# A change to a kernel

A Trainium2 kernel in raw Bass. Each change is traced through the code before it is run; then its result is given, and at the end why.

## The inputs

From the reference program:

~~~python
kernel_name = 'mk_gnn_preln_d1_gnn_r8_93fdd7'
_drawn_inputs = setup_inputs
def setup_inputs(seed: int=0):
    np.random.seed(seed)
    _w = jnp.asarray
    def _rec_inputs():
        import jax
        import jax.numpy as jnp
        _gk = jax.random.key(seed)
        x = -0.000202 + 1 * jax.random.normal(jax.random.fold_in(_gk, 1), (6250, 128), jnp.float32)
        _s = jax.random.randint(jax.random.fold_in(_gk, 2), (100000,), 0, 6250, jnp.int32)
        _d = jax.random.randint(jax.random.fold_in(_gk, 3), (100000,), 0, 6250, jnp.int32)
        _loop = jnp.arange(6250, dtype=jnp.int32)
        src = jnp.concatenate([_s, _d, _loop])
        dst = jnp.concatenate([_d, _s, _loop])
        _o = jnp.argsort(dst, stable=True)
        src = src[_o]
        dst = dst[_o]
        edge_type_3 = jax.random.randint(jax.random.fold_in(_gk, 12), (206250,), 0, 3, jnp.int32)
        node_type_3 = jax.random.randint(jax.random.fold_in(_gk, 13), (6250,), 0, 3, jnp.int32)
        return (x, src, dst, edge_type_3, node_type_3)
    x, src, dst, edge_type_3, node_type_3 = _rec_inputs()
    def _L0_gnn_setup():
        import jax, jax.numpy as jnp
        import numpy as np
        N_NODES = 6250
        N_EDGES = 100000
        D = 128
        T = 3
        NODE_IN = D + T * D
        key = jax.random.key(seed)
        ks = jax.random.split(key, 8)
        scale = 0.05
        return {'node_feature': jax.random.normal(ks[0], (N_NODES, D), jnp.float32), 'W_e': jax.random.normal(ks[1], (T, D, D), jnp.float32) * scale, 'b_e': jnp.zeros((T, D), jnp.float32), 'W_n': jax.random.normal(ks[2], (T, D, NODE_IN), jnp.float32) * scale, 'b_n': jnp.zeros((T, D), jnp.float32), 'edge_src': jax.random.randint(ks[3], (N_EDGES,), 0, N_NODES, jnp.int32), 'edge_dst': jax.random.randint(ks[4], (N_EDGES,), 0, N_NODES, jnp.int32), 'edge_type': jax.random.randint(ks[5], (N_EDGES,), 0, T, jnp.int32), 'node_type': jax.random.randint(ks[6], (N_NODES,), 0, T, jnp.int32)}
    _L0_gnn_all = _L0_gnn_setup()
    _L0_gnn_in = {k: v for k, v in _L0_gnn_all.items() if k in ('W_e', 'b_e', 'W_n', 'b_n')}
    del _L0_gnn_all
    return {'x': x, 'src': src, 'dst': dst, 'edge_type_3': edge_type_3, 'node_type_3': node_type_3, 'L0_gnn_W_e': _L0_gnn_in['W_e'], 'L0_gnn_b_e': _L0_gnn_in['b_e'], 'L0_gnn_W_n': _L0_gnn_in['W_n'], 'L0_gnn_b_n': _L0_gnn_in['b_n']}
def setup_inputs(seed=0):
    import zlib
    import numpy as np
    out = dict(_drawn_inputs(seed))
    spreads = {'L0_gnn_b_e': (0.0, 0.1), 'L0_gnn_b_n': (0.0, 0.1)}
    factors = {}
    for name, (base, spread) in spreads.items():
        noise = np.random.default_rng([zlib.crc32(name.encode()), seed]).standard_normal(out[name].shape)
        drawn = base * np.exp(spread * noise) if base else spread * noise
        out[name] = jnp.asarray(drawn.astype(out[name].dtype))
    for name, factor in factors.items():
        out[name] = (out[name] * factor).astype(out[name].dtype)
    return out
~~~

## The kernel

This version passes the check below. Parts that the changes do not touch are left out, as marked.

~~~python
import concourse.bass as bass
from concourse import mybir
from contextlib import ExitStack
F32 = mybir.dt.float32
I32 = mybir.dt.int32
BF16 = mybir.dt.bfloat16
F16 = mybir.dt.float16
I16 = mybir.dt.int16
ALU = mybir.AluOpType
ACT = mybir.ActivationFunctionType
AX_X = mybir.AxisListType.X
P = 128
T = 3
EPS = 1e-5
TPG = 4
GE = TPG * P
UN = 4
HN = 8
MN = 8
CHUNKS = (8, 24)
XB = 4
DEVIATE = (6, 23)
FAR = 1 << 20
PAD_SRC = 2666666
PAD_TYPE = -T * PAD_SRC
BATCHES = 26
BW = 2
WT = 15
WE = WT * P
LEAD = 12
SLOTS = 5
OFF = (0, 3, 9, 11)
WID = (8, 8, 7, 9)
WS = 9
MID = 9
WG = 20
D_OFF = (0, 4, 9, 13, 17, 21, 25, 29, 33, 36, 40, 44, 47, 51, 55)
D_WID = (9, 9, 7, 7, 7, 7, 6, 6, 6, 8, 8, 7, 9, 9, 9)
D_WS = 9
D_MID = 27
D_AT = (0, 7, 12)
ROUND = 12582912.0
SL = 64
CUT = (0, 10, 20, 29, 39, 47, 56, 64)
UNITS = ((0, 1), (2, 3), (4, 5, 6))
OWN = ((0, 1, 2, 3), (5, 6, 7, 8), (10, 11, 12, 13, 14))
CROSS = (4, 9)
BG = BW * len(UNITS)
HALF = 64
LEFT = 16
HB = 49
HOTS = 3
WIDE = 8
WAKE = 10
MC = 7
SLOPE = 15.5
SLACK = 64
AHEAD = 72
UNIT = 2.0 ** 24
LANE = (1.0, 16.0, 256.0)
FIELD = (0x00F, 0x0F0, 0x700)
DIGS = 4
RING_S = 6
RING_D = 6
def build(nc, x, src, dst, etype, ntype, w_e, b_e, w_n, b_n, out):
    N, D = x.shape
    E = src.shape[0]
    NB = -(-N // P)
    NF = N // P
    NR = N - NF * P
    NR16 = NR // 16 * 16
    G = -(-E // GE)
    GF = E // GE
    ER = E - GF * GE
    TD = T * D
    NW = BATCHES * BW
    E0 = E - NW * WE
    LR = LEAD + NW
    GD = -(-E0 // GE)
    NS = GD
    SF = E0 // GE
    SR = E0 - SF * GE
    PIECES = len(CUT) - 1
    NQ = T * BATCHES
    NP = D // P + T
    PW = 3 * D + 2
    BP = T * MC
    SB_ = 2
    GB = SB_ + 1
    ES = SB_ * GE
    WC = (WT + 1) // 2
    EW = ES + WC * P
    JT = HB * D_WS
    COUNT = (P, GD - P)
    assert D == P and NR and ER and GF == G - 1 and NB == MC * 7 and NB == HB
    assert SF == GD - 1 and SR and LR <= HALF and LR % 16 == 0 and BW * SL <= 128 and max(D_WID) == D_WS and WT % 2 == 1
    assert HB * max(z - a for a, z in zip(CUT, CUT[1:])) <= 512 and CUT[-1] == SL
    assert EW % 4 == 0 and OFF[-1] + WS == WG and D_OFF[-1] + D_WS == SL and JT < 2048
    assert BW * WE * LANE[-1] < UNIT and SLOPE * G * 1.0 <= N and P < GD <= 2 * P
    table = nc.dram_tensor("message_table", [NB * P, TD], F32, kind="Internal").ap()
    table_rows = table.rearrange("n (t d) -> (n t) d", t=T)
    own_hT = nc.dram_tensor("own_hT", [NB, D, P], F32, kind="Internal").ap()
    D0, D1 = 1, NS - 7
    def group_at(s):
        return NS - 1 - s
    PART = [(b, t) for t in range(T) for b in range(2)] + [(b, t) for b in range(2, BATCHES) for t in range(T)]
    Q_OF = {part: q for q, part in enumerate(PART)}
    DENSE = [("build", k) for k in range(BG)]
# ... lines 109 to 116 left out
    SPLIT = (-1, -1, -1, 0, 0, 1, 1, 2, 3, 3, 4, 5, 5, 6, 7, 7, 8, 9, 9, 10, 11)
    FIRST_USE = {Q_OF[0, m // MC] * MC + m % MC: m for m in range(BP)}
    def splits_at(s):
        return [m for m in range(BP) if SPLIT[m] == s]
    EARLY = BG
    SIZE = {"prod": 3, "finish": 9}
    BUILD_SIZE = (2, 2, 3)
    def size(piece):
        kind, i = piece
        return BUILD_SIZE[i % 3] if kind == "build" else SIZE[kind]
# ... lines 127 to 140 left out
    def reach_s(g):
        return (SLOPE * g - SLACK - MID) // P, (SLOPE * g + AHEAD + WG - 1) // P
    def reach_d(w):
        first = SLOPE / TPG * (E0 // P + w * WT)
        return (first - SLACK - D_MID) // P, (first + AHEAD + SL - 1) // P
    def touches(g, i):
        return reach_s(g)[0] <= i <= reach_s(g)[1]
    def wide_touches(w, i):
        return reach_d(w)[0] <= i <= reach_d(w)[1]
# ... lines 150 to 162 left out
    HAND = dealt([])
    for _ in range(6):
        HAND = dealt([f + 1 for f in plan(HAND)[4]])
    PROD_STEP, LAST, READY, ORDER, FIN = plan(HAND)
    def pieces(s):
        return HAND.get(s, [])
    LATE = [j for j in range(NB) if FIN[j] > LAST[NQ - 2] + 2]
    SECOND = LATE[1::2]
    def bank_last(j):
        return max([k for k in range(j) if (k in SECOND) == (j in SECOND)], default=None)
    STEPS = FIN[-1] + 3
    BLOCK_AT = {i: FIN[j] for j, i in enumerate(ORDER)}
    def gone(i, s):
        return i < 0 or i >= NB or BLOCK_AT[i] <= s - 2
    def finished(s):
        return len([f for f in FIN if f <= s - 2])
    def ring_bases():
        base, at, moves, top = int(reach_s(group_at(0))[1]) - RING_S + 1, {}, {}, int(reach_s(group_at(0))[1])
        for s in range(NS):
            low, high = (max(int(v), 0) for v in reach_s(group_at(s)))
            while gone(top, s) and top > high:
                top -= 1
            if low < base:
                new = top - RING_S + 1
                assert new <= low and new < base, (s, low, top, base)
                moves[s] = (base, new, [(i - base, i - new) for i in range(top, base - 1, -1)], (0, base - new))
                base = new
            assert high < base + RING_S
            at[s] = base
        return at, moves
    def wide_bases():
        base, at, moves, first, seen = int(reach_d(0)[0]), {}, {}, int(reach_d(0)[0]), 0
        for b in range(BATCHES):
            s = LAST[Q_OF[b, 0]] + 2
            low, high = int(reach_d(b * BW)[0]), int(reach_d(b * BW + BW - 1)[1])
            while gone(first, s) and first < low:
                first += 1
            if high >= base + RING_D:
# ... lines 201 to 207 left out
    BASE_S, MOVES_S = ring_bases()
    BASE_D, MOVES_D = wide_bases()
    assert not {0, 1} & set(MOVES_D)
    MOVED_AT = sorted([(s, "s", s) for s in MOVES_S] + [(LAST[Q_OF[b, 0]] + 2, "d", b) for b in MOVES_D])
    ADD_S, ADD_D, THROUGH, MOVED = [], [], [], {}
    n = 0
    for s in range(STEPS):
# ... lines 215 to 225 left out
        if s < NS:
            n += 1
            ADD_S.append(n)
        THROUGH.append(n)
    def places(j):
        i, step, out, wait = ORDER[j], FIN[j] + 1, [], THROUGH[READY[ORDER[j]]]
        moved = [(kind, k) for s, kind, k in MOVED_AT if s <= step]
        if any(touches(g, i) for g in range(NS)):
            out.append(("s", i - BASE_S[min(step, NS - 1)]))
        if any(wide_touches(w, i) for w in range(NW)):
            out.append(("d", i - BASE_D[max(b for b in range(BATCHES) if b == 0 or LAST[Q_OF[b, 0]] + 2 <= step)]))
        return out, max([wait] + [MOVED[m] for m in moved])
    def sums_of(s):
        return [q for q in range(NQ) if LAST[q] + 1 == s]
    def turns_of(s):
        return [q for q in range(NQ) if LAST[q] + 1 == s]
    def adds_of(s):
        return [q for q in range(NQ) if LAST[q] + 2 == s]
    def fin_at(s):
        return [j for j in range(NB) if FIN[j] == s]
    SWITCH = min(p for p in range(NQ * MC) if PROD_STEP[p] >= SPLIT[-1] + 3)
    def slot_of(p):
        return p % 2 if p < SWITCH else p % DIGS
    SLOT_USER = [max([o for o in range(max(p - 2 * DIGS, 0), p) if slot_of(o) == slot_of(p)], default=None)
                 for p in range(NQ * MC)]
    LEFT_OVER, COMING = {}, {}
# ... lines 252 to 262 left out
    CHECK = LAST[NQ - 1] + 2
    with ExitStack() as ctx:
        def sb(name, shape, dt=F32):
            return ctx.enter_context(nc.sbuf_tensor(name, shape, dt))
        def sem(name):
            return ctx.enter_context(nc.semaphore(name))
        ring_s = sb("ring_s", [P, T, LEFT + RING_S * P])
        ring_d = sb("ring_d", [P, T, RING_D * P])
        ring = {"s": ring_s[:, :, LEFT:], "d": ring_d[:, :, :]}
        mem = sb("mem", [P, T * NB * PW // 2])
        planes = mem[:, :].bitcast(BF16).rearrange("p (t h w) -> p t h w", t=T, h=NB)
        raw = mem[:, :].rearrange("p (t h w) -> p t h w", t=T, h=NB)[:, :, :, D // 2:D // 2 + D]
        def chunk(m):
            return m // MC, slice(m % MC * MC, (m % MC + 1) * MC)
# ... lines 277 to 279 left out
        def prep(a, k):
            return a[:, k * EW:(k + 1) * EW]
        def near(a):
            return a[:, 0:ES].rearrange("p (b j) -> p b j", b=SB_)
        def far(a):
            return a[:, ES:EW]
        FW = EW - ES
        SPARE_AT = EW + 4 * FW
        EDGES_AT = SPARE_AT + 7 * TD + 8 * P
# ... lines 289 to 297 left out
        AB = HB * BW * SL
        KEPT = [u for own in OWN for u in own]
        JW = HB * sum(D_WID[u] for u in KEPT)
        JAT = {u: HB * sum(D_WID[v] for v in KEPT if v < u) for u in KEPT}
        JB = max(AB, NB * D)
        arena = sb("arena", [P, JB + -(-JW // 2)])
        counts = [arena[:, a * AB // 2:(a + 1) * AB // 2].bitcast(I16).rearrange("p (h c) -> p h c", h=HB)
                  for a in range(2)]
        jhot = arena[:, JB:].bitcast(BF16)
        xb = arena[:, 0:NB * D]
        wn_raw = arena[:, NB * D:NB * D + T * NP * D].rearrange("p (t i) -> p t i", t=T)
        lhot = sb("lhot", [P, len(KEPT), P], BF16)
        jmid = {u: sb(f"jmid{u}", [P, 1, HB * D_WID[u]], BF16) for u in CROSS}
        lmid = {u: sb(f"lmid{u}", [P, 1, P], BF16) for u in CROSS}
        onehot = sb("onehot", [P, 4, TPG, T * WS])
        iota_c = sb("iota_c", [P, 1])
        iota_j = sb("iota_j", [P, HB * D_WS], F16)
        iota_l = sb("iota_l", [P, P], F16)
        ident = sb("ident", [P, P])
# ... lines 317 to 338 left out
        consts_at = 7 * TD + 6 * P
        off_v = spare[:, consts_at:consts_at + WC]
        wid_v = spare[:, consts_at + WC:consts_at + 2 * WC]
        upper = spare[:, consts_at + 2 * WC:consts_at + 2 * WC + 1]
        firsts = spare[:, consts_at + 2 * WC + 1:consts_at + 2 * WC + 4]
        fields = sb("fields", [P, DIGS * MC * P // 2])
        dig = fields[:, :].bitcast(I16).rearrange("p (s h c) -> p s h c", s=DIGS, h=MC)
        dig_f = fields[:, :].bitcast(F16).rearrange("p (s h c) -> p s h c", s=DIGS, h=MC)
        weT = fields[:, 0:TD]
        be_all = fields[:, TD:TD + TD // 2].bitcast(BF16)
        wnT = sb("wnT", [P, NP, TD])
        bn_all = sb("bn_all", [P, TD], BF16)
        ones = sb("ones", [P, P], BF16)
        pick = sb("pick", [3, 2])
        ntT = sb("ntT", [P, NB])
        mask = sb("mask", [P, T, NB])
        stats = sb("stats", [P, 4, 6])
        mv = sb("mv", [P, NB, 2])
        std = sb("std", [P, NB])
        rstd = sb("rstd", [P, NB])
        nbias = sb("nbias", [P, NB])
        eps = sb("eps", [P, 1])
        zero = sb("zero", [P, 1])
        warm = sb("warm", [P, 1])
        work = mem[:, EDGES_AT + 5 * EW:EDGES_AT + 5 * EW + 4 * TD + 12 * D]
        msg = work[:, 0:4 * TD].rearrange("p (s t) -> p s t", s=4)
        more = rows[:, SB_:SLOTS, :, :].rearrange("p s u d -> p (s u d)")
        def msg_at(i):
            s = i % MN
            return msg[:, s, :] if s < UN else more[:, (s - UN) * TD:(s - UN + 1) * TD]
        h = work[:, 4 * TD:4 * TD + 4 * D].rearrange("p (s d) -> p s d", s=4)
        hT = work[:, 4 * TD + 4 * D:4 * TD + 12 * D].rearrange("p (s d) -> p s d", s=HN)
        own = sb("own", [P, 8 * D])
        xr = own[:, 0:4 * D].rearrange("p (s d) -> p s d", s=4)
        hT_own = own[:, 4 * D:8 * D].rearrange("p (s d) -> p s d", s=4)
        rest_of = [m[:, 0:MC * D].rearrange("p (h d) -> p h d", h=MC) for m in (fields[:, MC * D:], own)]
        fb_h_own = fields[:, 0:D]
        fb_hT_own = fields[:, D:2 * D]
        slots = sb("slots", [BW * SL, 2, D])
        seen = mv[:, :, :].rearrange("p h k -> p (h k)")[:, 0:NQ]
        seen_all = sb("seen_all", [BW * SL, 1])
        seen_ok = sb("seen_ok", [1, 2])
        ps = [ctx.enter_context(nc.psum_tensor(f"ps{i}", [P, 512], F32)) for i in range(8)]
        psT = ps[0:2]
        psH = [ps[2], ps[3], ps[6], ps[7]]
        psE = ps[4:6]
        psS = ps[0]
        psI = ps[1]
        psB = ps[2:5]
        psQ = ps[5:7]
        psF = ps[7]
        def sums_bank(j):
            return psQ[(NQ - 2) % 2] if j in SECOND else psF
        edges_in = sem("edges_in")
        x_in = [sem(f"x_in{i}") for i in range(3)]
        we_in = sem("we_in")
        wn_in = sem("wn_in")
        bias_in = sem("bias_in")
        small_in = sem("small_in")
        zeroed = sem("zeroed")
        consts = sem("consts")
        windows = sem("windows")
        lead_ok = sem("lead_ok")
        ident_ok = sem("ident_ok")
        types_ok = sem("types_ok")
        bias_ok = sem("bias_ok")
        pads = sem("pads")
        xpad = sem("xpad")
        dv = sem("dv")
        w_t = sem("w_t")
        w_c = sem("w_c")
        stat = sem("stat")
        var_ok = sem("var_ok")
        std_ok = sem("std_ok")
        norm_ok = sem("norm_ok")
        idx_ok = sem("idx_ok")
        key_ok = sem("key_ok")
        jkey_ok = sem("jkey_ok")
        low_ok = sem("low_ok")
        turn_t = sem("turn_t")
        turn_a = sem("turn_a")
        turn_d = sem("turn_d")
        ok_all = sem("ok_all")
        ctl_ok = sem("ctl_ok")
        acc_zero = sem("acc_zero")
        h_ok = sem("h_ok")
        h_t = sem("h_t")
        hT_ok = sem("hT_ok")
        tab_mm = sem("tab_mm")
        tab_msg = [sem(f"tab_msg{i}") for i in range(UN)]
        tab_out = [sem(f"tab_out{i}") for i in range(MN)]
        landed = [sem(f"landed{i}") for i in range(SLOTS)]
        hot_ok = sem("hot_ok")
        grp_mm = sem("grp_mm")
        acc_add = sem("acc_add")
        m_in = [sem(f"m_in{i}") for i in range(MC)]
        m_top = sem("m_top")
        m_rest = sem("m_rest")
        m_mid = sem("m_mid")
        m_low = sem("m_low")
# ... lines 439 to 442 left out
        d_build = sem("d_build")
        d_count = sem("d_count")
        d_prod = sem("d_prod")
        d_sum = sem("d_sum")
# ... lines 447 to 477 left out
        ROWS_OUT = [16 * len(range(s, NB, MN)) for s in range(MN)]
        SETS = "AAAAAADDDADAADADA"
        IDX, LOW, KEY, PAIR, OK, TYP = 4, 6, 7, 9, 15, 16
        TURN_AT = (22, 24, 26, 28, 30, 32, 34, 36, 41, 42, 43, 44, 45, 46, 47)
        SHARED = 35
        ZEROED = [(one, t, a) for one in (ring_s, ring_d) for t in range(T) for a in range(0, one.shape[2], GE)]
        EDGE_LOADS = 3 * 6 + 4
        G16 = (SF - P) // 16 * 16
        CUTS = (0,) + CHUNKS + (NB,)
        X_PARTS = -(-(NF - CHUNKS[1]) // XB)
        def blk(i):
            return slice(i * D, (i + 1) * D)
        def act_has(i):
            return i % 2 == 0 or i < SHARED
        def wide_keys(to, m):
            n = 2 * TPG
            b = (m - PAIR) // 3
            return (to[:, :, b * n:(b + 1) * n].rearrange("p w (c h) -> p c h w", h=2),
                    psE[m % 2][:, :].rearrange("p (c h w) -> p c h w", h=2, w=HALF)[:, :, :, LEAD:LR])
        def bank_of(i, p):
            return i // 3 * PIECES + p
        def set_sem(m):
            e = SETS[m]
            return turn_a if e == "A" else turn_d, SETS[:m + 1].count(e)
        block = ctx.enter_context(nc.Block())
        @block.sync
        def _(sp):
            def load_x_rows(a, b, c):
                sp.dma_start(xb[:, a * D:b * D],
                             x[a * P:b * P, :].rearrange("(b p) d -> p b d", p=P)).then_inc(x_in[c], 16)
            arrays = ((e_src, src), (e_typ, etype), (e_dst, dst))
            def first_groups(to, e0):
                sp.dma_start(near(to)[0:P, 0, :], e0[0:P * GE]
                             .rearrange("(r j) -> r j", j=GE)).then_inc(edges_in, 16)
            def more_groups(to, e0):
                sp.dma_start(near(to)[0:G16, 1, :], e0[P * GE:(P + G16) * GE]
                             .rearrange("(r j) -> r j", j=GE)).then_inc(edges_in, 16)
            def last_groups(to, e0):
                sp.dma_start(near(to)[G16:SF - P, 1, :], e0[(P + G16) * GE:SF * GE]
                             .rearrange("(r j) -> r j", j=GE)).then_inc(edges_in, 16)
                sp.dma_start(near(to)[SF - P:GD - P, 1, 0:SR], e0[SF * GE:E0]
                             .rearrange("(r j) -> r j", r=1)).then_inc(edges_in, 16)
            def dense_tiles(e0):
                return e0[E0 - LEAD * WE:E].rearrange("(w u j) -> w u j", u=WT, j=P)
            def dense_rows(to, e0):
                here = far(to).rearrange("p (c j) -> p c j", j=P)
                for h in range(2):
                    sp.dma_start(here[h * HALF:h * HALF + LR, 0:WC - h, :],
                                 dense_tiles(e0)[:, h:WT:2, :]).then_inc(edges_in, 16)
# ... lines 527 to 558 left out
            def load_planes(m):
                if m >= MC:
                    sp.wait_ge(m_top, m - MC + 1)
                t, at = chunk(m)
                sp.dma_start(raw[:, t, at, :], table[at.start * P:at.stop * P, t * D:(t + 1) * D]
                             .rearrange("(h p) d -> p h d", p=P)).then_inc(m_in[m % MC], 16)
            def load_x(j):
                i = ORDER[j]
                if j >= 4:
                    sp.wait_ge(o_st[j % 4], 16 * (j // 4))
                n = min(P, N - i * P)
                sp.dma_start(xr[0:n, j % 4, :], x[i * P:i * P + n, :]).then_inc(x_ld[j % 4], 16)
                sp.dma_start(hT_own[:, j % 4, :], own_hT[i, :, :]).then_inc(hT_ld[j % 4], 16)
            def store(j):
                i = ORDER[j]
                sp.wait_ge(fin_ok, j + 1)
                n = min(P, N - i * P)
                sp.dma_start(out[i * P:i * P + n, :], xr[0:n, j % 4, :]).then_inc(o_st[j % 4], 16)
# ... lines 577 to 590 left out
        def _(pool):
# ... lines 592 to 602 left out
            pool.iota(bound[:, SB_:GB], [[0, 1]], base=E0 // P - LEAD * WT, channel_multiplier=WT,
                      allow_small_or_imprecise_dtypes=True).then_inc(consts, 1)
            pool.iota(iota_j[:, :], [[1, HB * D_WS]], base=1, channel_multiplier=0,
                      allow_small_or_imprecise_dtypes=True).then_inc(consts, 1)
            pool.iota(iota_l[:, :], [[1, P]], base=1, channel_multiplier=0,
# ... lines 608 to 646 left out
        def _(pe):
            n = [0]
            def weight(a):
                if n[0] >= 2:
                    pe.wait_ge(w_c, n[0] - 1)
                pe.transpose(psT[n[0] % 2][:, 0:P], a, ident[:, :]).then_inc(w_t, 1)
                n[0] += 1
            pe.wait_ge(consts, 6)
            for k in range(WAKE):
                pe.matmul(psE[k % 2][:, 0:HB * WIDE], iota_l[:, :], iota_j[:, 0:HB * WIDE], start=True, stop=True)
            pe.wait_ge(ident_ok, 1)
            pe.wait_ge(we_in, 16)
            for t in range(T):
                weight(we_raw[:, t, :])
            def tr(i):
                pe.wait_ge(h_ok, i + 1)
                pe.transpose(psT[i % 2][:, 0:P], h[:, i % UN, :], ident[:, :]).then_inc(h_t, 1)
            def mm(i):
# ... lines 665 to 675 left out
                pe.matmul(psH[s][:, 0:TD], hT[:, i % HN, :], weT[:, :], start=False, stop=True).then_inc(tab_mm, 1)
            def turn(m, n, cols):
                if m >= 2:
                    pe.wait_ge(*set_sem(m - 2))
                for u in range(n):
                    t = pe.transpose(psE[m % 2][:, u * P:(u + 1) * P], cols(u), ident[:, :])
                t.then_inc(turn_t, 1)
            def row(m, n, col):
                pe.wait_ge(*set_sem(m - 2))
                for b in range(n):
                    t = pe.matmul(psE[m % 2][0:1, b * P:(b + 1) * P], col(b), ident[:, :], start=True, stop=True)
                t.then_inc(turn_t, 1)
            def part(u):
                return slice(u * P, (u + 1) * P)
            pe.wait_ge(w_c, n[0])
            tr(0)
            for i in range(NB):
                if i + 1 < NB:
                    tr(i + 1)
                mm(i)
                if i in TURN_AT:
                    m = TURN_AT.index(i)
                    if m < IDX:
                        if m == 0:
                            pe.wait_ge(wn_in, 16)
                        turn(m, T, lambda t: wn_raw[:, t, m * D:(m + 1) * D])
                    elif m < LOW:
                        if m == IDX:
                            pe.wait_ge(idx_ok, 1)
                        turn(m, TPG, lambda u: e_idx[:, m - IDX, part(u)])
                    elif m < KEY:
                        pe.wait_ge(low_ok, 1)
                        row(m, GB, lambda b: lo[:, b:b + 1])
                    elif m < PAIR:
                        if m == KEY:
                            pe.wait_ge(key_ok, 1)
                        turn(m, TPG, lambda u: near(e_key)[:, m - KEY, part(u)])
                    else:
                        if m == PAIR:
                            pe.wait_ge(jkey_ok, 1)
                        b, a = divmod(m - PAIR, 3)
                        turn(m, TPG, lambda u: e_jlo[:, a, part(TPG * b + u)])
            pe.wait_ge(ok_all, 1)
            row(OK, 1, lambda b: all_ok[:, 0:1])
            pe.wait_ge(types_ok, 1)
            turn(TYP, 1, lambda t: nt_f)
            for k in range(UN):
                pe.wait_ge(tab_msg[k], len(range(k, NB, UN)))
            pe.wait_ge(*set_sem(OK))
            pe.wait_ge(*set_sem(TYP))
            def gathered(s):
                pe.wait_ge(landed[s % SLOTS], 16 * TPG * (s // SLOTS + 1))
                pe.wait_ge(hot_ok, s + 1)
                if s >= 1:
                    pe.wait_ge(acc_add, ADD_S[s - 1])
                to = psS[:, 0:T * WG].rearrange("p (t w) -> p t w", t=T)
                for u in range(TPG):
                    m = pe.matmul(to[:, :, OFF[u]:OFF[u] + WS], rows[:, s % SLOTS, u, :],
                                  onehot[:, s % 4, u, :].rearrange("p (t w) -> p t w", t=T),
                                  start=(u == 0), stop=(u == TPG - 1), skip_group_check=True)
                m.then_inc(grp_mm, 1)
            def hots(i, u):
                if u in CROSS:
                    return lmid[u][:, 0, :], jmid[u][:, 0, :]
                return lhot[:, KEPT.index(u), :], jhot[:, JAT[u]:JAT[u] + HB * D_WID[u]]
            def count(i):
                pe.wait_ge(dhot_ok, i + 1)
                for p in UNITS[i % 3]:
                    m = bank_of(i, p)
                    if m >= 3:
                        pe.wait_ge(d_count, m - 2)
                    low, high = CUT[p], CUT[p + 1]
                    tiles = [u for u in range(WT) if D_OFF[u] < high and D_OFF[u] + D_WID[u] > low]
                    for u in tiles:
                        a, z = max(D_OFF[u], low), min(D_OFF[u] + D_WID[u], high)
                        rows_hot, cols_hot = hots(i, u)
                        t = pe.matmul(psB[m % 3][:, HB * (a - low):HB * (z - low)], rows_hot,
                                      cols_hot[:, HB * (a - D_OFF[u]):HB * (z - D_OFF[u])],
                                      start=(u == tiles[0]), stop=(u == tiles[-1]), skip_group_check=True)
                    t.then_inc(d_build, 1)
            def product(i):
                q, c = divmod(i, MC)
                t = PART[q][1]
                if c == 0 and q >= 2:
                    pe.wait_ge(acc_add, ADD_D[q - 2])
                if i in FIRST_USE:
                    pe.wait_ge(m_low, FIRST_USE[i] + 1)
                pe.wait_ge(dig_ok, i + 1)
                for e in range(MC):
                    m = pe.matmul(psQ[q % 2][0:BW * SL, 0:3 * D + 1], dig_f[:, slot_of(i), e, :],
                                  planes[:, t, c * MC + e, 0:3 * D + 1], start=(c + e == 0),
                                  stop=(c == MC - 1 and e == MC - 1))
                m.then_inc(d_prod, 1)
            def turn_slots(q):
                pe.wait_ge(d_sum, q + 1)
                pe.transpose(psQ[q % 2][:, 3 * D:3 * D + BW * SL], slots[:, q % 2, :],
                             ident[0:BW * SL, 0:BW * SL]).then_inc(d_turn, 1)
            def finish(j):
                pe.wait_ge(hT_ld[j % 4], 16 * (j // 4 + 1))
                to = sums_bank(j)
                if bank_last(j) is not None:
                    pe.wait_ge(fin_ok, bank_last(j) + 1)
                if j in SECOND:
                    pe.wait_ge(acc_add, ADD_D[NQ - 2])
                pe.matmul(to[:, 0:TD], ones[:, :], bn_all[:, :], start=True, stop=False)
                pe.matmul(to[:, 0:TD], hT_own[:, j % 4, :], wnT[:, 0, :], start=False, stop=False)
                held, count = places(j)
                pe.wait_ge(acc_add, count)
                for k, (kind, at) in enumerate(held):
                    for t in range(T):
                        m = pe.matmul(to[:, 0:TD], ring[kind][:, t, at * P:(at + 1) * P], wnT[:, 1 + t, :],
                                      start=False, stop=(k == len(held) - 1 and t == T - 1))
                m.then_inc(fin_mm, 1)
            for kind, i in DENSE[0:EARLY]:
                count(i)
            for s in range(STEPS):
                if s < NS:
                    gathered(s)
                for j in fin_at(s - 1):
                    finish(j)
                for kind, i in pieces(s)[:2]:
                    if kind == "build":
                        count(i)
                    else:
                        product(i)
# ... lines 801 to 807 left out
                if s == CHECK + 1:
                    pe.wait_ge(d_count, BATCHES * BW * PIECES)
                    pe.wait_ge(seen_in, 1)
                    pe.matmul(psB[0][0:1, 0:P], seen_all[:, 0:1], ident[:, :], start=True, stop=True).then_inc(seen_t, 1)
            pe.wait_ge(ctl_ok, 1)
            rest = pe.value_load(flag[0:1, 0:1], min_val=0, max_val=1)
            with pe.If(rest > 0):
                turns = pe.alloc_register("turns")
                pe.reg_mov(turns, 16 * TPG)
                with pe.Fori(0, G) as r:
                    pe.wait_ge(fb_land, pe.snap(turns, min_val=1))
                    pe.reg_add(turns, turns, 16 * TPG)
                    with pe.Fori(0, NB) as k:
                        pe.wait_ge(fb_hot, r * NB + (k + 1))
                        for u in range(TPG):
                            m = pe.matmul(psS[:, 0:TD], rows[:, 0, u, :], fb_one[:, u, :],
                                          start=(u == 0), stop=(u == TPG - 1))
                        m.then_inc(fb_mm, 1)
# ... lines 826 to 836 left out
        def _(act):
# ... lines 838 to 844 left out
            def weight(o, a):
                act.wait_ge(w_t, n[0] + 1)
                act.copy(o, psT[n[0] % 2][:, 0:a]).then_inc(w_c, 1)
                n[0] += 1
            def deviations(c):
                a, b = CUTS[c], CUTS[c + 1]
                act.wait_ge(var_ok, c + 1)
                act.activation(std[:, a:b], mv[:, a:b, 1], ACT.Sqrt, bias=eps[:, 0:1]).then_inc(std_ok, 1)
            def norm(i):
                act.activation(h[:, i % UN, :], xb[:, blk(i)], ACT.Relu, scale=rstd[:, i:i + 1],
                               bias=nbias[:, i:i + 1]).then_inc(h_ok, 1)
            def copy_t(i):
                act.wait_ge(h_t, i + 1)
                if i >= HN:
                    act.wait_ge(tab_mm, i - HN + 1)
                    act.wait_ge(hT_out[i % HN], 16 * (i // HN))
                act.copy(hT[:, i % HN, :], psT[i % 2][:, 0:P]).then_inc(hT_ok, 1)
            def relu(i):
                act.wait_ge(tab_mm, i + 1)
                if i >= MN:
                    act.wait_ge(tab_out[i % MN], 16 * (i // MN))
                act.activation(msg_at(i), psH[i % UN][:, 0:TD], ACT.Relu).then_inc(tab_msg[i % UN], 1)
            def take(m):
                act.wait_ge(turn_t, m + 1)
                if m < IDX:
                    act.copy(wnT[:, m, :], psE[m % 2][:, 0:TD]).then_inc(turn_a, 1)
                    return
                if m < LOW:
                    b = m - IDX
                    act.copy(idx[:, b * P:b * P + COUNT[b], :].rearrange("p g u -> p u g"),
                             psE[m % 2][:, :].rearrange("p (u g) -> p u g", u=TPG)[:, :, 0:COUNT[b]]).then_inc(turn_a, 1)
                    return
                act.copy(*wide_keys(wkey if (m - PAIR) % 3 else jkey, m)).then_inc(turn_a, 1)
            act.wait_ge(zeroed, 2)
            act.activation(warm[:, :], eps[:, 0:1], ACT.Sqrt, bias=zero[:, 0:1])
            deviations(0)
            for t in range(T):
                weight(weT[:, t * D:(t + 1) * D], P)
            act.wait_ge(norm_ok, 1)
            norm(0)
            for i in range(NB):
                if i + 1 < NB:
                    if i + 1 in DEVIATE:
                        deviations(DEVIATE.index(i + 1) + 1)
                    if i + 1 in CHUNKS:
                        act.wait_ge(norm_ok, CHUNKS.index(i + 1) + 2)
                    norm(i + 1)
                copy_t(i)
                if i >= 1 and act_has(i - 1):
                    relu(i - 1)
                if i - 1 in TURN_AT and SETS[TURN_AT.index(i - 1)] == "A":
                    take(TURN_AT.index(i - 1))
            relu(NB - 1)
            act.wait_ge(turn_t, TYP + 1)
            act.copy(ntT[:, :], psE[TYP % 2][:, 0:NB]).then_inc(turn_a, 1)
            def counted(i):
                q, k = divmod(i, BG)
                if k == 0 and q >= 2:
                    act.wait_ge(dig_ok, (Q_OF[q - 2, T - 1] + 1) * MC)
                for p in UNITS[i % 3]:
                    m, n = bank_of(i, p), CUT[p + 1] - CUT[p]
                    a = k // 3 * SL + CUT[p]
                    act.wait_ge(d_build, m + 1)
                    act.copy(counts[q % 2][:, :, a:a + n],
                             psB[m % 3][:, 0:HB * n].rearrange("p (w h) -> p h w", w=n)).then_inc(d_count, 1)
            def plane_top(m):
                t, at = chunk(m)
                act.wait_ge(m_in[m % MC], 16 * (m // MC + 1))
                act.copy(planes[:, t, at, 0:D], raw[:, t, at, :]).then_inc(m_top, 1)
            def plane_mid(m):
                t, at = chunk(m)
                act.wait_ge(m_rest, m + 1)
                act.copy(planes[:, t, at, D:2 * D], rest_of[m % 2]).then_inc(m_mid, 1)
            for i in range(3):
                counted(i)
            plane_top(0)
            counted(3)
            plane_top(1)
            plane_mid(0)
            plane_top(2)
            counted(4)
            plane_mid(1)
            counted(5)
            plane_mid(2)
            act.wait_ge(turn_d, SETS[:OK + 1].count("D"))
            for s in range(STEPS):
                if s > 0:
                    for m in splits_at(s - 1):
                        plane_mid(m)
                for kind, i in pieces(s):
                    if kind == "build":
                        counted(i)
                for m in splits_at(s):
                    plane_top(m)
            act.wait_ge(ctl_ok, 1)
            rest = act.value_load(flag[0:1, 0:1], min_val=0, max_val=1)
            with act.If(rest > 0):
                act.wait_ge(d_prod, NQ * MC)
                for a in range(4):
                    act.wait_ge(o_st[a], 16 * len(range(a, NB, 4)))
                edges = (src, etype, dst)
                with act.Fori(0, GF) as r:
                    act.wait_ge(fb_free, r + 1)
                    for a in range(3):
                        act.dma_start(fb_raw[:, a, :].unsqueeze(1), edges[a][0:GF * GE].rearrange("(g p u) -> p g u", u=TPG, p=P)
                                      [:, bass.ds(r, 1), :]).then_inc(fb_in, 16)
                act.wait_ge(fb_free, GF + 2)
                for a in range(3):
                    m = ER // TPG
                    act.dma_start(fb_raw[0:m, a, :], edges[a][GF * GE:GF * GE + m * TPG]
                                  .rearrange("(p u) -> p u", u=TPG)).then_inc(fb_in, 16)
                    act.dma_start(fb_raw[m:m + 1, a, 0:ER % TPG], edges[a][GF * GE + m * TPG:E]
                                  .rearrange("(p u) -> p u", p=1)).then_inc(fb_in, 16)
                act.wait_ge(fb_add, G * NB)
                def again(i, n, at):
                    act.wait_ge(fb_row, i + 1)
                    act.dma_start(xr[0:n, 0, :], x[at, :]).then_inc(fb_x, 16)
                    act.wait_ge(fb_x, i * 16 + 16)
                    act.activation(fb_h_own, xr[:, 0, :], ACT.Relu, scale=rstd[:, bass.ds(i, 1)],
                                   bias=nbias[:, bass.ds(i, 1)]).then_inc(fb_h, 1)
                    act.copy(fb_stage[:, :, :], nodes[:, :, bass.ds(i * P, P)])
                    act.wait_ge(fb_t, i + 1)
                    act.copy(fb_hT_own, psF[:, TD:TD + P]).then_inc(fb_hT, 1)
                    act.wait_ge(fb_row, i + 2)
                    act.dma_start(out[at, :], xr[0:n, 0, :]).then_inc(fb_out, 16)
                    act.wait_ge(fb_out, i * 16 + 16)
# ... lines 971 to 974 left out
        def _(dve):
            c = [0]
            def link(ins):
                c[0] += 1
                ins.then_inc(dv, 1)
                dve.wait_ge(dv, c[0])
# ... lines 981 to 1002 left out
            link(dve.tensor_tensor(bound[:, SB_:GB], bound[:, SB_:GB], upper[:, :], ALU.subtract))
            def three_rows(b, to):
                part, top = bias_p, bias_h
                left = bias[b]
                for k in range(2):
                    link(dve.tensor_copy(top[:, k, :], left))
                    link(dve.scalar_tensor_tensor(out=part[:, k, :], in0=top[:, k, :], scalar=pick[:, k:k + 1], in1=left,
                                                  op0=ALU.mult, op1=ALU.add))
                    left = part[:, k, :]
                return dve.tensor_copy(to, left)
            def sums(i):
                dve.bn_stats(stats[:, i % 4, :], xb[:, blk(i)]).then_inc(stat, 1)
            def moments(i):
                dve.wait_ge(stat, i + 1)
                return dve.bn_aggr(mv[:, i, :], stats[:, i % 4, :])
            def chunk_stats(a, b, whole=True):
                sums(a)
                for i in range(a, b):
                    if i + 1 < b:
                        sums(i + 1)
                    m = moments(i)
                if whole:
                    m.then_inc(var_ok, 1)
            def inverses(k):
                a, b = CUTS[k], CUTS[k + 1]
                dve.wait_ge(std_ok, k + 1)
                link(dve.reciprocal(rstd[:, a:b], std[:, a:b]))
                dve.scalar_tensor_tensor(out=nbias[:, a:b], in0=mv[:, a:b, 0], scalar=-1.0, in1=rstd[:, a:b],
                                         op0=ALU.mult, op1=ALU.mult).then_inc(norm_ok, 1)
            def relu(i):
                dve.wait_ge(tab_mm, i + 1)
                if i >= MN:
                    dve.wait_ge(tab_out[i % MN], 16 * (i // MN))
                dve.tensor_scalar(msg_at(i), psH[i % UN][:, 0:TD], 0.0, None, ALU.max).then_inc(tab_msg[i % UN], 1)
# ... lines 1037 to 1044 left out
            def parts(a, u):
                return near(a)[:, :, u * P:(u + 1) * P]
            def tile(a, u):
                return far(a)[:, u * P:(u + 1) * P]
            def level(a):
                return a[:, 0:SB_].unsqueeze(2)
# ... lines 1051 to 1080 left out
            def unsigned(a):
                return a.bitcast(mybir.dt.uint32)
# ... lines 1083 to 1098 left out
            dve.tensor_scalar(e_jlo[:, 2, :].bitcast(I32), far(e_typ), 2.0 ** 25, 127 * 2.0 ** 23, ALU.mult, ALU.add)
            link(dve.scalar_tensor_tensor(out=e_jlo[:, 0, :], in0=far(e_rel), scalar=float(HB), in1=e_hi,
                                          op0=ALU.mult, op1=ALU.add))
            link(dve.scalar_tensor_tensor(out=e_jlo[:, 0, :], in0=e_jlo[:, 0, :], scalar=1.0,
# ... lines 1103 to 1108 left out
            def hot(s):
                if s >= 4:
                    dve.wait_ge(grp_mm, s - 3)
                dve.tensor_tensor(onehot[:, s % 4, :, :], iota_b, key[:, group_at(s), :].unsqueeze(2).to_broadcast(shape),
                                  ALU.is_equal).then_inc(hot_ok, 1)
            def dense_hot(i):
                b, k = divmod(i, BG)
                w, kind = b * BW + k // 3, k % 3
                if i >= 3:
                    o = i - 3 if kind == 2 else i - 2
                    dve.wait_ge(d_build, bank_of(o, UNITS[o % 3][-1]) + 1)
                def column_hot(to, u):
                    dve.tensor_scalar(to, iota_j[:, 0:HB * D_WID[u]], jkey[:, w, u:u + 1], wkey[:, w, u:u + 1],
                                      ALU.is_equal, ALU.mult)
                numbers = iota_l[:, :] if i < 2 else iota_n
                for u in OWN[kind]:
                    column_hot(jhot[:, JAT[u]:JAT[u] + HB * D_WID[u]], u)
                if kind < 2:
                    u = CROSS[kind]
# ... lines 1128 to 1133 left out
                dve.tensor_tensor(lhot[:, at:at + n, :], numbers.unsqueeze(1).to_broadcast(full),
                                  lkey[:, w, u:u + n].unsqueeze(2).to_broadcast(full),
                                  ALU.is_equal).then_inc(dhot_ok, 1)
            def taken(m, to, n):
                dve.wait_ge(turn_t, m + 1)
                return to.rearrange("p g u -> p u g"), psE[m % 2][:, :].rearrange("p (u g) -> p u g", u=TPG)[:, :, 0:n]
            def take_low():
                dve.wait_ge(turn_t, LOW + 1)
                got = psE[LOW % 2]
                for base in sorted(set(BASE_S.values())):
                    here = [group_at(s) for s in range(NS) if BASE_S[s] == base]
                    m = dve.tensor_scalar(col_s[:, min(here):max(here) + 1], got[0:1, min(here):max(here) + 1],
                                          float(LEFT - P * base), 0.0, ALU.add, ALU.max)
                wide = got[0:1, SB_ * P + LEAD:SB_ * P + LR].rearrange("p (b k) -> p b k", k=BW)
                for base in sorted(set(BASE_D.values())):
# ... lines 1149 to 1152 left out
                dve.wait_ge(turn_d, 1)
                dve.tensor_scalar(col_s[:, 0:GD], col_s[:, 0:GD], float(LEFT + RING_S * P - WG), None, ALU.min)
                link(dve.tensor_scalar(col_d[:, :, 0:BW], col_d[:, :, 0:BW], float(RING_D * P - SL), None, ALU.min))
            def take_key(b):
                dve.tensor_copy(*taken(KEY + b, key[:, b * P:b * P + COUNT[b], :], COUNT[b])).then_inc(turn_d, 1)
            def take_low_bits(b):
                m = PAIR + 3 * b + 1
                dve.wait_ge(turn_t, m + 1)
                to, got = wide_keys(lkey, m)
                dve.tensor_scalar(to, got, 1.0, None, ALU.add).then_inc(turn_d, 1)
            relu(SHARED)
            take_low()
# ... lines 1165 to 1170 left out
            link(dve.tensor_reduce(all_ok[:, :], e_ok, AX_X, ALU.min))
            dve.sem_inc(ok_all, 1)
            relu(SHARED + 8)
            take_low_bits(0)
            dve.wait_ge(turn_a, 1)
            own_w = wnT[:, 0, :].rearrange("p (t o) -> p t o", t=T)
            dve.tensor_tensor(own_w, own_w, ident[:, :].unsqueeze(1).to_broadcast([P, T, D]), ALU.add)
            dve.wait_ge(small_in, 32)
            dve.tensor_copy(nt_f, nt_raw).then_inc(types_ok, 1)
            relu(SHARED + 10)
            dve.wait_ge(turn_a, SETS[:PAIR + 3].count("A"))
            dve.wait_ge(turn_d, SETS[:PAIR + 2].count("D"))
            dense_hot(0)
            relu(SHARED + 12)
            take_low_bits(1)
            dve.wait_ge(turn_a, SETS[:PAIR + 6].count("A"))
            dve.wait_ge(turn_d, SETS[:PAIR + 5].count("D"))
            dense_hot(1)
            assert SHARED + 12 == NB - 2
            dve.wait_ge(turn_t, OK + 1)
            link(dve.tensor_reduce(rest_row[:, :], psE[OK % 2][0:1, 0:P], AX_X, ALU.min))
            dve.sem_inc(turn_d, 1)
            cols = [dve.alloc_register(f"col{k}") for k in range(4)]
            dense_cols = [dve.alloc_register(f"dense_col{k}") for k in range(4)]
            def at_col(reg, width, most):
                return bass.ds(dve.snap(reg, min_val=0, max_val=most), width)
            def add_to(there, sums_, count):
                if count > 1:
                    dve.wait_ge(acc_add, count - 1)
                dve.tensor_tensor(there, sums_, there, ALU.add).then_inc(acc_add, 1)
            def add_scaled(there, sums_, scale, count):
                if count > 1:
                    dve.wait_ge(acc_add, count - 1)
                dve.scalar_tensor_tensor(out=there, in0=sums_, scalar=scale, in1=there,
                                         op0=ALU.mult, op1=ALU.add).then_inc(acc_add, 1)
            def shift(one, move, step, count):
                steps_, (a, n) = move[2], move[3]
                dve.wait_ge(fin_mm, finished(step))
                for k, (was, now) in enumerate(steps_):
                    dve.wait_ge(acc_add, count - len(steps_) - 1 + k)
                    dve.tensor_copy(one[:, :, now * P:(now + 1) * P], one[:, :, was * P:(was + 1) * P]).then_inc(acc_add, 1)
                dve.wait_ge(acc_add, count - 1)
                dve.memset(one[:, :, a * P:(a + n) * P], 0.0).then_inc(acc_add, 1)
            def add(s):
                g = group_at(s)
                if s == 0 or g % 4 == 3:
                    dve.load(cols, col_s[0:1, g - g % 4:g - g % 4 + 4])
                dve.wait_ge(grp_mm, s + 1)
                add_to(ring_s[:, :, at_col(cols[g % 4], WG, LEFT + RING_S * P - WG)], psS[:, 0:T * WG].rearrange("p (t w) -> p t w", t=T), ADD_S[s])
            def dense_add(q):
                b, t = PART[q]
                if t == 0 or b < 2:
                    if t == 0 and b in MOVES_D:
                        shift(ring["d"], MOVES_D[b], LAST[q] + 2, MOVED["d", b])
                    dve.load(dense_cols, col_d[0:1, b, :])
                dve.wait_ge(d_turn, q + 1)
                for k in range(BW):
                    add_scaled(ring_d[:, t, at_col(dense_cols[k], SL, RING_D * P - SL)],
                               psQ[q % 2][:, 3 * D + k * SL:3 * D + (k + 1) * SL], UNIT / LANE[t], ADD_D[q] - BW + k + 1)
            def digits(p):
                q, c = divmod(p, MC)
                b, t = PART[q]
                if t == 0 and c == 0:
                    dve.wait_ge(d_count, BW * PIECES * (b + 1))
                if SLOT_USER[p] is not None:
                    dve.wait_ge(d_prod, SLOT_USER[p] + 1)
                if p == SWITCH:
                    dve.wait_ge(m_low, BP)
                dve.tensor_scalar(dig[:, slot_of(p), :, :], counts[b % 2][:, c * MC:(c + 1) * MC, :], FIELD[t], None,
                                  ALU.bitwise_and).then_inc(dig_ok, 1)
            def all_seen():
                dve.wait_ge(d_sum, NQ)
                link(dve.tensor_reduce(seen_all[:, :], seen[:, :], AX_X, ALU.add))
                dve.sem_inc(seen_in, 1)
            def judge():
                dve.wait_ge(seen_t, 1)
                link(dve.tensor_reduce(seen_ok[:, 0:1], psB[0][0:1, 0:P], AX_X, ALU.add))
                link(dve.scalar_tensor_tensor(out=seen_ok[:, 1:2], in0=seen_ok[:, 0:1], scalar=float(NW * WE),
                                              in1=rest_row[:, :], op0=ALU.is_equal, op1=ALU.mult))
                dve.tensor_scalar(flag[:, 0:1], seen_ok[:, 1:2], -1.0, 1.0, ALU.mult, ALU.add).then_inc(ctl_ok, 1)
            def dense_sum(q):
                dve.wait_ge(d_prod, (q + 1) * MC)
                if q >= 2:
                    dve.wait_ge(d_turn, q - 1)
                dve.tensor_scalar(seen[:, q:q + 1], psQ[q % 2][0:BW * SL, 3 * D:3 * D + 1], UNIT / LANE[PART[q][1]], None, ALU.mult)
                dve.tensor_reduce(slots[:, q % 2, :], psQ[q % 2][0:BW * SL, 0:3 * D].rearrange("p (v d) -> p d v", v=3),
                                  AX_X, ALU.add).then_inc(d_sum, 1)
            def plane_rest(m):
                t, at = chunk(m)
                dve.wait_ge(m_top, m + 1)
                if m >= 2:
                    dve.wait_ge(m_low, m - 1)
                dve.tensor_tensor(rest_of[m % 2], raw[:, t, at, :], planes[:, t, at, 0:D], ALU.subtract).then_inc(m_rest, 1)
            def plane_low(m):
                t, at = chunk(m)
                dve.wait_ge(m_mid, m + 1)
                dve.tensor_tensor(planes[:, t, at, 2 * D:3 * D], rest_of[m % 2], planes[:, t, at, D:2 * D],
                                  ALU.subtract).then_inc(m_low, 1)
            def finish(j):
                i = ORDER[j]
                dve.wait_ge(x_ld[j % 4], 16 * (j // 4 + 1))
                dve.wait_ge(fin_mm, j + 1)
                for t in range(T):
                    if t:
                        dve.wait_ge(fin_part, (T - 1) * j + t)
                    dve.scalar_tensor_tensor(out=xr[:, j % 4, :], in0=sums_bank(j)[:, t * D:(t + 1) * D], scalar=mask[:, t, i:i + 1],
                                             in1=xr[:, j % 4, :], op0=ALU.mult, op1=ALU.add).then_inc(
                                                 fin_part if t < T - 1 else fin_ok, 1)
# ... lines 1279 to 1332 left out
            with dve.If(rest > 0):
# ... lines 1334 to 1337 left out
                def rest_group(r):
# ... lines 1339 to 1347 left out
                    with dve.Fori(0, NB) as k:
# ... lines 1349 to 1353 left out
                        there = nodes[:, :, bass.ds(k * P, P)]
                        dve.tensor_tensor(there, psS[:, 0:TD].rearrange("p (n t) -> p t n", t=T), there,
                                          ALU.add).then_inc(fb_add, 1)
                        dve.wait_ge(fb_add, r * NB + (k + 1))
# ... lines 1358 to 1379 left out
_INS = ["x", "src", "dst", "edge_type_3", "node_type_3", "L0_gnn_W_e", "L0_gnn_b_e", "L0_gnn_W_n", "L0_gnn_b_n"]
def kernel(**inputs):
# ... lines 1382 to 1387 left out
    for name in _INS:
        a = _np.ascontiguousarray(inputs[name])
        arrays[f"in_{name}_dram"] = a
        args.append(nc.dram_tensor(f"in_{name}_dram", a.shape, _mybir.dt.from_np(a.dtype), kind="ExternalInput").ap())
    shape = _np.shape(inputs["x"])
    out = nc.dram_tensor("out_dram", shape, _mybir.dt.float32, kind="ExternalOutput").ap()
# ... lines 1394 to 1397 left out
~~~

## The check

Each version is built for the chip and then run in the instruction-level simulator with its race detector on. The run must end, and the outputs must be finite and agree with the reference within bounds. A version can fail by a data race, a semaphore race, a deadlock, NaN or inf, wrong values, a read of memory that it has not written, or a refusal by the build. The simulator fills memory that was never written with NaN and refuses most reads of bytes that still belong to an earlier tile. The race detector takes semaphore waits and drains, with what follows from them, as order. Queue order serves between TensorE's matmuls and transposes, except in the row-tile case below; on another engine it does not order a compute instruction's write after an earlier compute instruction's read, whatever the distance. It also counts as data races, when nothing orders them, two engines on one PSUM bank and 32-partition quadrant, reads included; two matmuls from different row tiles of one tiling mode into one bank and quadrant; and two Pool instructions in which different Q7 cores both read or both write the same 16 partitions, the cores being counted from each operand's start partition. A wait on an engine's compute instruction covers its earlier compute instructions. Most reads of SBUF or PSUM bytes last written under another tensor's name are refused, padding included.

## Change 1, to the kernel above

~~~diff
--- before.py
+++ after.py
@@ -384,9 +384,12 @@
         psE = ps[4:6]
         psS = ps[0]
         psI = ps[1]
-        psB = ps[2:5]
+        psB = ps[2:4]
+        psS2 = ps[4]
         psQ = ps[5:7]
         psF = ps[7]
+        def group_sums(s):
+            return (psS, psS2)[s % 2][:, 0:T * WG].rearrange("p (t w) -> p t w", t=T)
         def sums_bank(j):
             return psQ[(NQ - 2) % 2] if j in SECOND else psF
         edges_in = sem("edges_in")
@@ -726,9 +729,9 @@
             def gathered(s):
                 pe.wait_ge(landed[s % SLOTS], 16 * TPG * (s // SLOTS + 1))
                 pe.wait_ge(hot_ok, s + 1)
-                if s >= 1:
-                    pe.wait_ge(acc_add, ADD_S[s - 1])
-                to = psS[:, 0:T * WG].rearrange("p (t w) -> p t w", t=T)
+                if s >= 2:
+                    pe.wait_ge(acc_add, ADD_S[s - 2])
+                to = group_sums(s)
                 for u in range(TPG):
                     m = pe.matmul(to[:, :, OFF[u]:OFF[u] + WS], rows[:, s % SLOTS, u, :],
                                   onehot[:, s % 4, u, :].rearrange("p (t w) -> p t w", t=T),
@@ -742,14 +745,14 @@
                 pe.wait_ge(dhot_ok, i + 1)
                 for p in UNITS[i % 3]:
                     m = bank_of(i, p)
-                    if m >= 3:
-                        pe.wait_ge(d_count, m - 2)
+                    if m >= 2:
+                        pe.wait_ge(d_count, m - 1)
                     low, high = CUT[p], CUT[p + 1]
                     tiles = [u for u in range(WT) if D_OFF[u] < high and D_OFF[u] + D_WID[u] > low]
                     for u in tiles:
                         a, z = max(D_OFF[u], low), min(D_OFF[u] + D_WID[u], high)
                         rows_hot, cols_hot = hots(i, u)
-                        t = pe.matmul(psB[m % 3][:, HB * (a - low):HB * (z - low)], rows_hot,
+                        t = pe.matmul(psB[m % 2][:, HB * (a - low):HB * (z - low)], rows_hot,
                                       cols_hot[:, HB * (a - D_OFF[u]):HB * (z - D_OFF[u])],
                                       start=(u == tiles[0]), stop=(u == tiles[-1]), skip_group_check=True)
                     t.then_inc(d_build, 1)
@@ -906,7 +909,7 @@
                     a = k // 3 * SL + CUT[p]
                     act.wait_ge(d_build, m + 1)
                     act.copy(counts[q % 2][:, :, a:a + n],
-                             psB[m % 3][:, 0:HB * n].rearrange("p (w h) -> p h w", w=n)).then_inc(d_count, 1)
+                             psB[m % 2][:, 0:HB * n].rearrange("p (w h) -> p h w", w=n)).then_inc(d_count, 1)
             def plane_top(m):
                 t, at = chunk(m)
                 act.wait_ge(m_in[m % MC], 16 * (m // MC + 1))
@@ -1216,7 +1219,7 @@
                 if s == 0 or g % 4 == 3:
                     dve.load(cols, col_s[0:1, g - g % 4:g - g % 4 + 4])
                 dve.wait_ge(grp_mm, s + 1)
-                add_to(ring_s[:, :, at_col(cols[g % 4], WG, LEFT + RING_S * P - WG)], psS[:, 0:T * WG].rearrange("p (t w) -> p t w", t=T), ADD_S[s])
+                add_to(ring_s[:, :, at_col(cols[g % 4], WG, LEFT + RING_S * P - WG)], group_sums(s), ADD_S[s])
             def dense_add(q):
                 b, t = PART[q]
                 if t == 0 or b < 2:
~~~

### Trace

1. Hunks in order.
   - Bank table: `psB` shrinks from `ps[2:5]` to `ps[2:4]`. `psS2 = ps[4]` is new, and `group_sums(s)` alternates `ps[0]` and `ps[4]`, columns 0:60.
   - `gathered`: the wait on `acc_add` goes from `ADD_S[s - 1]` to `ADD_S[s - 2]`, starting at s = 2. The target is `group_sums(s)`.
   - `count`: the `d_count` wait goes from `m - 2` at m >= 3 to `m - 1` at m >= 2. The bank is `psB[m % 2]`.
   - ACT `counted`: it reads `psB[m % 2]`.
   - DVE `add`: it reads `group_sums(s)`.

2. Bank map now. `psT` = 0, 1. `psH` = 2, 3, 6, 7. `psE` = 4, 5. `psB` = 2, 3. The group sums use 0 and 4, `psQ` 5 and 6, `psF` 7. Is bank 4 shared with anything live in the main loop? The former user `psB[2]` is gone from both `count` and `counted`. `psQ` starts at 5. Among the printed lines only `psE[0]` remains, and that belongs to the setup turns.

3. Can a setup reader of bank 4 still be active at `gathered(1)`, which has no `acc_add` wait? Even values of m use bank 4; the last is TYP = 16, read by `act.copy(ntT[:, :], psE[TYP % 2][:, 0:NB]).then_inc(turn_a, 1)`. In `SETS`, the A positions are 0–5, 9, 11, 12, 14, 16, so `set_sem(16)` is (`turn_a`, 11). The A increments come from one engine, in `take` order, with the ntT copy last. PE runs `pe.wait_ge(*set_sem(TYP))` before any group. Earlier even turns are covered by `pe.wait_ge(*set_sem(m - 2))`: m = 10 (D) is waited by turn 12, and m = 14 (A) by turn 16. The odd one, OK = 15, uses bank 5 and has its own wait. Bank 4 is free.

4. Group sums by hand.
   - s = 0: bank 0, no `acc_add` wait. Its earlier readers are the `copy_t` and weight copies. `mm` is partly left out, but the `tab_msg` waits follow every table product, which needs `hT`, copied out of `psT`.
   - s = 1: bank 4, closed in step 3.
   - s = 2: bank 0 waits for `ADD_S[0]`, the increment of `add(0)`, the last reader of bank 0.
   - s = 3: bank 4 waits for `ADD_S[1]`.
   - s = 100: bank 0 after `add(98)`.
   - E0 = 206250 - 52 * 1920 = 106410, so NS = 208. The last trip, s = 207, uses bank 4 after `add(205)`.

   The reader waits `dve.wait_ge(grp_mm, s + 1)` and selects by the same s. `grp_mm` rises on the last of four matmuls, and matmuls complete in order. With DVE reading bank 0 for s while PE writes bank 4 for s + 1, the banks differ, so no collision follows.

5. Does `acc_add` reaching `ADD_S[s - 2]` really mean `add(s - 2)` is done? `add_to` waits for `count - 1` before incrementing, as do `add_scaled` and each `shift` move. The increments form one DVE chain, so a value identifies one instruction. No second increment can meet the wait early.

6. Accumulation in bank 4. `start=(u == 0)` clears the written bits over the whole 2 KiB bank, which is the zero region the Trainium skill's PSUM page describes. Offsets 0, 3, 9, 11 with width 9 cover columns 0..19 in each of the three types. Overlaps add and fresh columns overwrite, leaving no column out. No other open group lives in bank 4, so nothing else loses its bits.

7. What else did the removed wait on `add(s - 1)` order for PE?
   - The ring read in `finish` has its own `pe.wait_ge(acc_add, count)` with the count from `places`.
   - `onehot` slots are protected by `dve.wait_ge(grp_mm, s - 3)`.
   - `psQ` reuse waits for `ADD_D[q - 2]`.
   - A ring move waits for `fin_mm`.
   - `rows` are read after `landed`. The refill of a slot by Pool is left out; its reader is PE, whose completion is `grp_mm`.

   None of the printed users relied on the dropped wait.

8. Dense banks by hand.
   - m = 0, 1: banks 2 and 3, no wait. Their earlier `relu` readers of `psH` are covered by the four `tab_msg` waits.
   - m = 2: bank 2 waits `d_count` >= 1, the copy of m = 0.
   - m = 3: bank 3 waits >= 2.
   - m = 200: bank 2 waits >= 199, which covers m = 198.
   - The last, m = 363, uses bank 3 and waits >= 362, which covers m = 361.

   ACT reads in m order through `bank_of`, with units (0,1), (2,3), (4,5,6). `psB[0]` for `seen_t` waits for all 364 counts. Closed for data.

9. Tighter waits can deadlock. For two-piece units the second piece needs the last copy of unit i - 1, a unit PE has fully issued. For kind 2, piece 6 needs piece 4 of the same unit copied, so ACT must be inside `counted(i)` while PE is inside `count(i)`. ACT waits only for `d_build` of piece 4, and `t.then_inc(d_build, 1)` fires per piece, before piece 6 waits. Within the unit there is no cycle.

10. Can ACT be stuck before `counted(i)` on later PE work?
    - Early part: PE runs counts 0..5 before `gathered(0)`. Count 5, piece m = 13, needs copy m = 11, so ACT must pass `plane_mid(0)`, `plane_top(2)`, `counted(4)` and `plane_mid(1)`. These need `m_rest` from `plane_rest(0)` and `plane_rest(1)`, which wait only for `m_top`. Units 0 to 2 of `SPLIT` are -1, that is, before step 0. The DVE main order is left out, but `dense_hot(5)` needs only `d_build` of unit 2, so nothing printed ties `plane_rest(1)` to count 5.
    - The `dig_ok` wait in `counted` occurs only at k = 0. Kind 1 at k = 1 needed the k = 0 copy in the old code too (piece 3 needed piece 0). That dependence is not new.
    - In the steps, `plane_mid` of step s - 1's splits can stand between `counted(i - 1)` and a kind-2 `counted(i)`. It waits for `plane_rest`, which needs `m_top` and an earlier `m_low`. A cycle would need DVE to hold that `plane_rest` behind a wait that needs count i itself, PE work behind it, or ACT work behind that `plane_mid`. Those DVE lines are left out, so the printed code shows none.

11. Other PE places. A `count` blocked longer delays later `gathered` and `product`; ACT needs neither for copies of units already built, except through the `dig_ok` case in step 10. Loosening `gathered` can only remove waits. The fallback keeps `psS`, and its printed matmuls wait for `fb_hot`. The legality of `group_sums` is that of the old operand: fp32, PSUM, 60 columns, DVE reading one PSUM input.

12. Weighing. The riskiest new access is the PE write to bank 4 at s = 1, closed by `pe.wait_ge(*set_sem(TYP))`; after that each bank follows `add(s - 2)`. The two-bank count is matched by `m - 1`. The remaining doubt is a stall through the unseen DVE order around `plane_rest`. The forecast is a pass.

Verdict before the run: it passes the check (chance of passing: 87 in 100).

### Result

The version passed the check.

## Why change 1 passed

A near version failed with a data race:

~~~text
PsumBankConflict: PSUM bank conflict (core 0): DVE READ(ps0) and the earlier PE WRITE(ps0) both use PSUM bank 0, partitions 0-31, and nothing orders them: the earlier instruction is PE instruction #273 and engine DVE is only synchronized with PE instructions through #269.
Prior Instruction I-3845 :  PE Matmult out=[dt.float32@ps0_set+139:[[512, 128], [20, 3], [1, 9]]] in=[dt.float32@onehot_set+189:[[432, 128], [1, 27]], dt.float32@rows_set+896:[[2560, 128], [1, 128]]] start_tensor_calc=False stop_tensor_calc=True tile_size=(128, 128) tile_position=(0, 0)  update:S[grp_mm]++1
[cut]
~~~

From that version to this one:

~~~diff
--- before.py
+++ after.py
@@ -385,9 +385,10 @@
         psS = ps[0]
         psI = ps[1]
-        psB = ps[2:5]
+        psB = ps[2:4]
+        psS2 = ps[4]
         psQ = ps[5:7]
         psF = ps[7]
         def group_sums(s):
-            return psS[:, s % 2 * P:s % 2 * P + T * WG].rearrange("p (t w) -> p t w", t=T)
+            return (psS, psS2)[s % 2][:, 0:T * WG].rearrange("p (t w) -> p t w", t=T)
         def sums_bank(j):
             return psQ[(NQ - 2) % 2] if j in SECOND else psF
@@ -745,6 +746,6 @@
                 for p in UNITS[i % 3]:
                     m = bank_of(i, p)
-                    if m >= 3:
-                        pe.wait_ge(d_count, m - 2)
+                    if m >= 2:
+                        pe.wait_ge(d_count, m - 1)
                     low, high = CUT[p], CUT[p + 1]
                     tiles = [u for u in range(WT) if D_OFF[u] < high and D_OFF[u] + D_WID[u] > low]
@@ -752,5 +753,5 @@
                         a, z = max(D_OFF[u], low), min(D_OFF[u] + D_WID[u], high)
                         rows_hot, cols_hot = hots(i, u)
-                        t = pe.matmul(psB[m % 3][:, HB * (a - low):HB * (z - low)], rows_hot,
+                        t = pe.matmul(psB[m % 2][:, HB * (a - low):HB * (z - low)], rows_hot,
                                       cols_hot[:, HB * (a - D_OFF[u]):HB * (z - D_OFF[u])],
                                       start=(u == tiles[0]), stop=(u == tiles[-1]), skip_group_check=True)
@@ -909,5 +910,5 @@
                     act.wait_ge(d_build, m + 1)
                     act.copy(counts[q % 2][:, :, a:a + n],
-                             psB[m % 3][:, 0:HB * n].rearrange("p (w h) -> p h w", w=n)).then_inc(d_count, 1)
+                             psB[m % 2][:, 0:HB * n].rearrange("p (w h) -> p h w", w=n)).then_inc(d_count, 1)
             def plane_top(m):
                 t, at = chunk(m)
~~~

The easiest place to break is the overlap the change creates: with the wait at `ADD_S[s - 2]`, PE may write group s while DVE still reads group s - 1. `return (psS, psS2)[s % 2][:, 0:T * WG]` keeps the two in different banks, 0 and 4; the next use of either bank waits for the `add` that read it.

The near version split only the columns: `psS[:, s % 2 * P:...]`. Its message shows PE writing `ps0_set+139`, which is 128 + `OFF[3]`, so an odd s at u = 3. `onehot_set+189` gives s % 4 = 1 and `rows_set+896` gives s % 5 = 1, so likely group 1. DVE was synchronized through #269, four matmuls before #273: likely `add(0)` reading columns 0:60. Disjoint columns of one bank still conflict. That rule is in the message's bank and partitions, in the check's text and on the PSUM page of the Trainium skill.

Bank 4 is free because `psB = ps[2:4]` gives it up and `pe.wait_ge(*set_sem(TYP))` follows its last printed setup reader. With two dense banks, piece m takes the bank of m - 2, and `pe.wait_ge(d_count, m - 1)` covers that copy.

On a chip. No chip run of this version is shown, and a pass in the simulator leaves that open.

The trace in hindsight. The forecast was right. Steps 3 and 4 decided it: bank 4 has no live reader, and groups s and s + 1 lie in different banks. Recounted and holding: `turn_a` 11, E0 = 106410, NS = 208, 364 dense pieces, and piece 13 of count 5 needing copy 11.

Step 2 is false in a detail: "that belongs to the setup turns". The `WAKE` matmuls also write `psE[k % 2]`, so bank 4 as well; they are earlier PE work before the turns, so the finding stands.

Step 10 rested on the left-out DVE main order, and step 7 on the left-out refill of `rows`. The pass settles both for the simulated inputs: no deadlock and no race was reported. The fallback of step 11 is not shown to have run.

To carry over. When a PSUM accumulator is double-buffered so that TensorE writes one half while VectorE reads the other, check that the halves lie in different banks, and recount the waits of whatever gave up the bank.
